# A change to a kernel

A Trainium2 kernel in Tile for eight cores. Each change is traced through the code before it is run; then its result is given, and at the end why.

## The inputs

From the reference program:

~~~python
kernel_name = 'mk_vit_tower_d1_tok_img256_r4_7624f6'
~~~

The reference program's inputs, by name, type and shape, before any split over the cores:

~~~text
x: bfloat16 [4, 64, 64, 64]
L0_tok_conv1_w: bfloat16 [16, 64]
L0_tok_conv1_b: bfloat16 [16]
L0_tok_bn_gamma: bfloat16 [16]
L0_tok_bn_beta: bfloat16 [16]
L0_tok_bn_mean: bfloat16 [16]
L0_tok_bn_var: bfloat16 [16]
L0_tok_conv2_w: bfloat16 [9, 16]
L0_tok_conv2_b: bfloat16 [9]
L0_attn_Wq: bfloat16 [64, 64]
L0_attn_bq: bfloat16 [64]
L0_attn_Wk: bfloat16 [64, 64]
L0_attn_bk: bfloat16 [64]
L0_attn_Wv: bfloat16 [64, 64]
L0_attn_bv: bfloat16 [64]
L0_attn_Wo: bfloat16 [64, 64]
L0_attn_bo: bfloat16 [64]
L0_ffn_gate_w: bfloat16 [64, 8]
L0_ffn_gate_b: bfloat16 [8]
L0_ffn_w1: bfloat16 [8, 64, 256]
L0_ffn_b1: bfloat16 [8, 256]
L0_ffn_w2: bfloat16 [8, 256, 64]
L0_ffn_b2: bfloat16 [8, 64]
~~~

## The kernel

This version passes the check below.

~~~python
import numpy as np
import ml_dtypes
import concourse.bass as bass
import concourse.tile as tile
from concourse import mybir
from concourse.libnrt import PhysicalAddress, logical_to_physical_core_id
from concourse.replica_groups import get_dma_mask_from_physical
F32 = mybir.dt.float32
BF = mybir.dt.bfloat16
AF = mybir.ActivationFunctionType
OP = mybir.AluOpType
AX = mybir.AxisListType
ET = mybir.EngineType
G = [list(range(8))]
BIG = 1.0e30
CAP = 2560
def input_shard_spec():
    return {"x": (("core_a", "core_b"), None, None, None)}
def _route(arm, r):
    me = arm.logical
    p = logical_to_physical_core_id(me - me % 8 + r, arm.node_id_4)
    q = PhysicalAddress.from_phys(p)
    return q.pnc, q.rid, get_dma_mask_from_physical(int(arm) % 128, p)
def _mask_between(arm, src, dst):
    base = arm.logical - arm.logical % 8
    a = logical_to_physical_core_id(base + src, arm.node_id_4)
    b = logical_to_physical_core_id(base + dst, arm.node_id_4)
    return get_dma_mask_from_physical(a, b)
def _consts():
    p = np.arange(128)
    ident = np.eye(128, dtype=np.float32)
    key = (p % 32) * 4 + p // 32
    lt = (key[:, None] < key[None, :]).astype(np.float32)
    bdiag = (p[:, None] // 32 == p[None, :] // 32).astype(np.float32)
    tie = np.zeros((128, 128), np.float32)
    tie[:, 0:8] = 8 - np.arange(8)[None, :]
    tie[0:8, 8:16] = np.eye(8)
    tie[0:8, 16:24] = -BIG * (1 - np.eye(8))
    tie[0, 32] = 1.0
    return np.concatenate([ident, lt, bdiag, tie], axis=1).astype(ml_dtypes.bfloat16)
def kernel(tc, ins, outs):
    nc = tc.nc
    V, S, T, P = nc.vector, nc.scalar, nc.tensor, nc.gpsimd
    mm = T.matmul
    out = outs[0]
    cst_d = nc.inline_tensor(_consts(), name="cst_d")
    before = (np.arange(8)[None, :] < np.arange(8)[:, None]).astype(np.float32)
    bef_d = nc.inline_tensor(before.astype(ml_dtypes.bfloat16), name="bef_d")
    with (
        tc.sbuf_pool(name="sb", bufs=1) as sb,
        tc.sbuf_pool(name="wk", bufs=2) as wk,
        tc.psum_pool(name="ps", bufs=1) as ps,
    ):
        def t(shape, dt, name):
            return sb.tile(shape, dt, name=name)
        def psS():
            return ps.tile([128, 1024], F32, name="Sx", tag="S", bufs=2)
        def psH(shape=(128, 512), dt=F32):
            return ps.tile(list(shape), dt, name="Hx", tag="H", bufs=2)
        UY = [ps.tile([128, 512], F32, name=f"UY{h}") for h in range(2)]
        pid = nc.sync.partition_id()
        xin = ins["x"]
        xc = t([64, 4, 2, 512], BF, "xc")
        xcv = xin[0].rearrange("c (q g r) w -> c q g (r w)", q=4, g=2)
        xo = t([128, 18, 64], BF, "xo")
        V.memset(xo[0:32, 0:1, :], 0.0)
        V.memset(xo[96:128, 17:18, :], 0.0)
        chan = bass.ds((pid % 2) * 32, 32)
        w1row = t([16, 64], BF, "w1row")
        prow = t([1, 5, 16], BF, "prow")
        c2in = t([9, 17], BF, "c2in")
        cst = t([128, 512], BF, "cst")
        S.dma_start(out=cst[:], in_=cst_d[:, :])
        P.dma_start(out=w1row[:], in_=ins["L0_tok_conv1_w"][:, :])
        for k, nm in enumerate(("conv1_b", "bn_gamma", "bn_beta", "bn_mean", "bn_var")):
            P.dma_start(out=prow[:, k, :], in_=ins["L0_tok_" + nm][:].unsqueeze(0))
        nc.sync.dma_start(out=xc[:, :, 0, :], in_=xcv[:, :, 0, :])
        S.dma_start(out=xc[:, :, 1, :], in_=xcv[:, :, 1, :])
        for q in range(4):
            lo, hi = q * 16 - 1, q * 16 + 17
            a, b = max(lo, 0), min(hi, 64)
            nc.sync.dma_start(
                out=xo[q * 32:q * 32 + 32, a - lo:a - lo + b - a, :],
                in_=xin[0, chan, a:b, :])
        P.dma_start(out=c2in[:, 0:16], in_=ins["L0_tok_conv2_w"][:, :])
        P.dma_start(out=c2in[:, 16:17], in_=ins["L0_tok_conv2_b"][:].unsqueeze(1))
        ident = cst[:, 0:128]
        lt = cst[:, 128:256]
        bdiag = cst[:, 256:384]
        tie = cst[:, 384:392]
        def col(v):
            return v[:].unsqueeze(1)
        wqkv = t([64, 3, 64], BF, "wqkv")
        bqkv = t([64, 3, 1], BF, "bqkv")
        for k, nm in enumerate("qkv"):
            S.dma_start(out=wqkv[:, k, :], in_=ins["L0_attn_W" + nm][:, :])
            P.dma_start(out=bqkv[:, k, :], in_=col(ins["L0_attn_b" + nm]))
        wo = t([64, 64], BF, "wo")
        S.dma_start(out=wo[:], in_=ins["L0_attn_Wo"][:, :])
        bo_bc = t([128, 64], BF, "bo_bc")
        P.dma_start(out=bo_bc[:], in_=ins["L0_attn_bo"][:].unsqueeze(0).to_broadcast([128, 64]))
        gw = t([64, 8], BF, "gw")
        P.dma_start(out=gw[:], in_=ins["L0_ffn_gate_w"][:, :])
        gb_bc = t([128, 8], BF, "gb_bc")
        P.dma_start(out=gb_bc[:], in_=ins["L0_ffn_gate_b"][:].unsqueeze(0).to_broadcast([128, 8]))
        w1 = t([128, 8, 256], BF, "w1")
        for h in range(2):
            nc.sync.dma_start(out=w1[64 * h:64 * h + 64], in_=ins["L0_ffn_w1"][:, :, :].rearrange("e d f -> d e f"))
        b1r = t([8, 256], BF, "b1r")
        P.dma_start(out=b1r[:], in_=ins["L0_ffn_b1"][:, :])
        w2 = t([128, 8, 2, 64], BF, "w2")
        for c in range(2):
            S.dma_start(out=w2[:, :, c, :], in_=ins["L0_ffn_w2"][:, c * 128:c * 128 + 128, :].rearrange("e f d -> f e d"))
        b2p = t([64, 64], BF, "b2p")
        P.memset(b2p[:], 0.0)
        P.dma_start(out=b2p[0:8, :], in_=ins["L0_ffn_b2"][:, :])
        bef = t([128, 8], BF, "bef")
        nc.sync.dma_start(out=bef[:], in_=bef_d[bass.ds(pid, 1), :].to_broadcast([128, 8]))
        eps = t([128, 1], F32, "eps")
        V.memset(eps[:], 1e-5)
        one1 = t([1, 1], F32, "one1")
        V.memset(one1[:], 1.0)
        Yt = t([128, 16, 66], BF, "Yt")
        P.memset(Yt[:], 0.0)
        ones = t([128, 128], BF, "ones")
        P.memset(ones[:], 1.0)
        ptr = psH((128, 1024), BF)
        T.transpose(ptr[0:64, 0:16], w1row[:], ident[0:16, 0:16])
        w1T = t([64, 32], BF, "w1T")
        V.memset(w1T[:], 0.0)
        V.tensor_copy(w1T[:, 0:16], ptr[0:64, 0:16])
        pf = t([1, 5, 16], F32, "pf")
        V.tensor_copy(pf[:], prow[:])
        srow = t([1, 16], F32, "srow")
        half = t([1, 16], F32, "half")
        V.memset(half[:], -0.5)
        V.tensor_scalar(srow[:], pf[:, 4, :], 1e-5, None, op0=OP.add)
        P.tensor_tensor(srow[:], srow[:], half[:], op=OP.pow)
        V.tensor_mul(srow[:], srow[:], pf[:, 1, :])
        brow = t([1, 16], F32, "brow")
        V.tensor_sub(brow[:], pf[:, 0, :], pf[:, 3, :])
        V.tensor_mul(brow[:], brow[:], srow[:])
        V.tensor_add(brow[:], brow[:], pf[:, 2, :])
        exprow = t([1, 2, 4, 32], F32, "exprow")
        V.memset(exprow[:], 0.0)
        V.memset(exprow[:, 1, :, 16:17], 1.0)
        V.tensor_copy(exprow[:, 0, :, 0:16], srow[:].unsqueeze(1).to_broadcast([1, 4, 16]))
        V.tensor_copy(exprow[:, 1, :, 0:16], brow[:].unsqueeze(1).to_broadcast([1, 4, 16]))
        psb = psH()
        for k in range(2):
            mm(psb[:, k:k + 1], exprow[:, k, :, :].rearrange("a q o -> a (q o)"), one1[:], start=True, stop=True)
        sbias = t([128, 2], F32, "sbias")
        V.tensor_copy(sbias[:], psb[:, 0:2])
        c2x = t([9, 4, 32], BF, "c2x")
        V.memset(c2x[:], 0.0)
        V.tensor_copy(c2x[:, :, 0:17], c2in[:].unsqueeze(1).to_broadcast([9, 4, 17]))
        pc2 = psH()
        mm(pc2[:, 0:9], c2x[:].rearrange("k q o -> k (q o)"), ident[0:9, 0:9], start=True, stop=True)
        c2s = t([128, 9], F32, "c2s")
        V.tensor_copy(c2s[:], pc2[:, 0:9])
        stat = t([128, 9, 128], BF, "stat")
        V.tensor_tensor(stat[:], c2s[:].unsqueeze(2).to_broadcast([128, 9, 128]),
                        bdiag.unsqueeze(1).to_broadcast([128, 9, 128]), op=OP.mult)
        pconv = psS()
        for g in range(2):
            for q in range(4):
                mm(pconv[q * 32:q * 32 + 32, g * 512:g * 512 + 512], w1T[:], xc[:, q, g, :],
                   start=True, stop=True, tile_position=(0, q * 32))
            S.activation(Yt[:, g * 8:g * 8 + 8, 1:65],
                         pconv[:, g * 512:g * 512 + 512].rearrange("p (r w) -> p r w", w=64),
                         AF.Relu, bias=sbias[:, 1:2], scale=sbias[:, 0:1])
        hps = [UY[0], UY[1]]
        for g in range(4):
            for i in range(3):
                wd = psS()
                for j in range(3):
                    mm(wd[:, j * 256:j * 256 + 256], stat[:, i * 3 + j, :],
                       Yt[:, 4 * g:4 * g + 4, 2 - j:66 - j], start=True, stop=True)
                pr = wk.tile([128, 3, 4, 64], BF, name="pr")
                V.tensor_tensor(pr[:].rearrange("p j r w -> p j (r w)"),
                                xo[:, i + 4 * g:i + 4 * g + 4, :].rearrange("p r w -> p (r w)").unsqueeze(1).to_broadcast([128, 3, 256]),
                                wd[:, 0:768].rearrange("p (j f) -> p j f", j=3), op=OP.mult)
                ho = hps[g // 2][:, (g % 2) * 256:(g % 2) * 256 + 256].rearrange("p (r w) -> p r w", w=64)
                mm(ho, ident, pr[:, 1, :, :], start=(i == 0), stop=False, skip_group_check=True)
                mm(ho[:, :, 1:64], ident, pr[:, 0, :, 0:63], start=False, stop=False, skip_group_check=True)
                mm(ho[:, :, 0:63], ident, pr[:, 2, :, 1:64], start=False, stop=(i == 2), skip_group_check=True)
        h0b = t([128, 16, 64], F32, "h0b")
        xx = t([128, 2, 1024], BF, "xx")
        xk = xx[:, 0, :].rearrange("p (t w) -> p t w", w=64)
        xT = xx[:, 1, :].rearrange("p (u k) -> p u k", k=128)
        V.memset(xk[:, :, 63:64], 1.0)
        def norm_stats(srcs, n, nm, on_act):
            st = wk.tile([128, n, 6], F32, name="st" + nm)
            for k in range(n):
                V.bn_stats(st[:, k, :], srcs(k))
            mean = wk.tile([128, n], F32, name="mean" + nm)
            var = wk.tile([128, n], F32, name="var" + nm)
            d = wk.tile([128, n], F32, name="d" + nm)
            V.tensor_add(mean[:], st[:, :, 1], st[:, :, 4])
            V.tensor_sub(d[:], st[:, :, 1], st[:, :, 4])
            V.tensor_add(var[:], st[:, :, 2], st[:, :, 5])
            V.tensor_mul(d[:], d[:], d[:])
            V.tensor_scalar(d[:], d[:], 0.25, 1e-5, op0=OP.mult, op1=OP.add)
            V.scalar_tensor_tensor(var[:], var[:], 1.0 / 64.0, d[:], op0=OP.mult, op1=OP.add)
            rstd = wk.tile([128, n], F32, name="rstd" + nm)
            P.tensor_tensor(rstd[:], var[:], nhalf[:, 0:n], op=OP.pow)
            nmr = wk.tile([128, n], F32, name="nmr" + nm)
            V.scalar_tensor_tensor(nmr[:], mean[:], -0.5, rstd[:], op0=OP.mult, op1=OP.mult)
            return rstd, nmr
        nhalf = t([128, 16], F32, "nhalf")
        V.memset(nhalf[:], -0.5)
        hv = [hps[k][:].rearrange("p (t w) -> p t w", w=64) for k in range(2)]
        rstd, nmr = norm_stats(lambda k: hps[k // 8][:, (k % 8) * 64:(k % 8) * 64 + 64], 16, "a", True)
        for k in range(16):
            V.tensor_scalar(xk[:, k, 0:63], hv[k // 8][:, k % 8, 0:63], rstd[:, k:k + 1], nmr[:, k:k + 1],
                            op0=OP.mult, op1=OP.add)
        for k in range(2):
            V.tensor_tensor(h0b[:, 8 * k:8 * k + 8, :], hv[k], bo_bc[:].unsqueeze(1).to_broadcast([128, 8, 64]), op=OP.add)
        ptx = psH((128, 1024), BF)
        for u in range(8):
            T.transpose(ptx[:, u * 128:u * 128 + 128], xx[:, 0, u * 128:u * 128 + 128], ident)
        V.tensor_copy(xx[:, 1, :], ptx[:])
        xx2 = t([128, 2, 1024], BF, "xx2")
        with tc.collective(replica_groups=G, shared_outs=[xx2[:]], sems=1, stream="x") as cc:
            for arm in tc.SwitchCoreId([ET.Pool]):
                pnc, rid, msk = _route(arm, arm.logical % 8 ^ 1)
                cc.remote_dma(xx2[:], xx[:], remote_sem=cc.sems[0], pid=pnc, routing_id=rid, dma_engine_mask=msk)
            cc.wait_inc(cc.sems[0], bin(msk).count("1"), acquire=[xx2[:]])
        xkt = [xx[:, 0, :].rearrange("p (t w) -> p t w", w=64), xx2[:, 0, :].rearrange("p (t w) -> p t w", w=64)]
        xTt = [xx[:, 1, :].rearrange("p (u k) -> p u k", k=128), xx2[:, 1, :].rearrange("p (u k) -> p u k", k=128)]
        wf = t([64, 3, 64], F32, "wf")
        wl = t([64, 3], F32, "wl")
        V.tensor_copy(wl[:], wqkv[:, :, 63])
        for k in range(3):
            V.tensor_scalar(wf[:, k, :], wqkv[:, k, :], wl[:, k:k + 1], None, op0=OP.subtract)
        V.tensor_copy(wf[:, 0, 63:64], bqkv[:, 0, :])
        V.tensor_copy(wf[:, 2, 63:64], bqkv[:, 2, :])
        wkm = t([64, 64], F32, "wkm")
        V.tensor_copy(wkm[:], wf[:, 1, :])
        V.tensor_copy(wkm[:, 63:64], bqkv[:, 1, :])
        V.memset(wf[:, 1, 63:64], 0.0)
        wqd = t([64, 2, 64], F32, "wqd")
        V.tensor_copy(wqd[:], wf[:, 0, :].unsqueeze(1).to_broadcast([64, 2, 64]))
        wkd = t([64, 2, 64], F32, "wkd")
        V.tensor_copy(wkd[:], wf[:, 1, :].unsqueeze(1).to_broadcast([64, 2, 64]))
        wvd = t([64, 2, 64], F32, "wvd")
        V.tensor_copy(wvd[:], wf[:, 2, :].unsqueeze(1).to_broadcast([64, 2, 64]))
        wkmd = t([64, 2, 64], F32, "wkmd")
        V.tensor_copy(wkmd[:], wkm[:].unsqueeze(1).to_broadcast([64, 2, 64]))
        e0 = t([64, 1], F32, "e0")
        V.tensor_copy(e0[:], cst[0:64, 416:417])
        pwo = psH((128, 1024), BF)
        T.transpose(pwo[0:64, 0:64], wo[:], ident[0:64, 0:64])
        woT = t([64, 64], F32, "woT")
        V.tensor_copy(woT[:], pwo[0:64, 0:64])
        pw = psH()
        fl = lambda a: a[:].rearrange("d a w -> d (a w)")
        mm(pw[:, 0:128], fl(wqd), fl(wkd), start=True, stop=True)
        mm(pw[:, 128:192], fl(wvd), woT[:], start=True, stop=True)
        mm(pw[:, 192:193], fl(wqd), e0[:], start=True, stop=True)
        mm(pw[:, 193:194], fl(wkmd), e0[:], start=True, stop=True)
        aT = t([128, 128], BF, "aT")
        V.tensor_scalar(aT[:], pw[:, 0:128], 0.125, None, op0=OP.mult)
        wov = t([128, 64], BF, "wov")
        V.tensor_copy(wov[:], pw[:, 128:192])
        mq = t([128, 2], BF, "mq")
        V.tensor_copy(mq[:], pw[:, 192:194])
        gwd = t([64, 8], BF, "gwd")
        V.tensor_copy(gwd[:], gw[:])
        mst = t([128, 8, 256], BF, "mst")
        P.memset(mst[:], 0.0)
        dn = t([8, 16], F32, "dn")
        V.tensor_copy(dn[:], cst[0:8, 392:408])
        b1m = t([8, 8, 256], BF, "b1m")
        for e in range(8):
            P.tensor_scalar(b1m[:, e, :], b1r[:], dn[:, e:e + 1], dn[:, 8 + e:9 + e], op0=OP.mult, op1=OP.add)
        for h in range(2):
            P.tensor_copy(mst[64 * h:64 * h + 8], b1m[:])
        qT = t([128, 16, 128], BF, "qT")
        qTv = qT[:].rearrange("p (u h) k -> p h u k", h=2)
        for n in range(2):
            for h in range(2):
                pq = psH()
                mm(pq[:], aT[64 * h:64 * h + 64, :], xT[64 * h:64 * h + 64, 4 * n:4 * n + 4, :], start=True, stop=True)
                V.tensor_copy(qTv[:, h, 4 * n:4 * n + 4, :], pq[:].rearrange("p (u k) -> p u k", k=128))
        pm = [psH(), psH()]
        for k in range(16):
            h = k % 2
            mm(pm[h][:, (k // 2) * 2:(k // 2) * 2 + 2], xT[64 * h:64 * h + 64, k // 2, :], mq[64 * h:64 * h + 64, :], start=True, stop=True)
        msk2 = t([128, 16, 2], F32, "msk2")
        for h in range(2):
            V.tensor_scalar(msk2[:].rearrange("p (u h) c -> p h u c", h=2)[:, h],
                            pm[h][:, 0:16].rearrange("p (u c) -> p u c", c=2), 0.0, None, op0=OP.not_equal)
        rmask = t([128, 16], F32, "rmask")
        V.tensor_mul(rmask[:], msk2[:, :, 0], msk2[:, :, 1])
        h1 = t([128, 16, 64], F32, "h1")
        ysc = t([128, 16, 64], F32, "ysc")
        oneh = t([128, 16, 8], BF, "oneh")
        prb = t([128, 16], F32, "prb")
        ohp = [t([128, 4, 2, 64], BF, f"ohp{k}") for k in range(2)]
        for o in ohp:
            P.memset(o[:], 0.0)
        def attention(b):
            tiles = slice(4 * b, 4 * b + 4)
            steps = []
            for s in range(2):
                for u in range(0, 8, 2):
                    for h in range(2):
                        steps.append((s, h, (u, u + 1)))
            for n, (s, h, us) in enumerate(steps):
                st = psS()
                for k, u in enumerate(us):
                    mm(st[:, k * 512:k * 512 + 512], xTt[s][64 * h:64 * h + 64, u, :],
                       qT[64 * h:64 * h + 64, tiles, :], start=True, stop=True)
                pt = wk.tile([128, 1024], BF, name="pt", bufs=4)
                S.activation(pt[:], st[:], AF.Exp)
                for k, u in enumerate(us):
                    for q in range(4):
                        for r in range(2):
                            mm(UY[r][:, q * 64:q * 64 + 64],
                               pt[64 * r:64 * r + 64, k * 512 + q * 128:k * 512 + q * 128 + 128],
                               xkt[s][64 * r:64 * r + 64, 2 * u + h, :],
                               start=(n == 0 and k == 0 and q == 0), stop=(n == 15 and k == 1), skip_group_check=True)
        def ffn(b):
            tl = slice(4 * b, 4 * b + 4)
            u = wk.tile([128, 4, 64], F32, name="u")
            V.tensor_copy(u[:].rearrange("p t w -> p (t w)"), UY[0][:, 0:256])
            V.tensor_tensor(u[:].rearrange("p t w -> p (t w)"), u[:].rearrange("p t w -> p (t w)"), UY[1][:, 0:256], op=OP.add)
            rz = wk.tile([128, 4], F32, name="rz")
            V.reciprocal(rz[:], u[:, :, 63])
            V.tensor_mul(rz[:], rz[:], rmask[:, tl])
            un = wk.tile([128, 4, 64], BF, name="un")
            V.tensor_tensor(un[:], u[:], rz[:].unsqueeze(2).to_broadcast([128, 4, 64]), op=OP.mult)
            pt = psH((128, 1024), BF)
            for k in range(2):
                T.transpose(pt[:, k * 128:k * 128 + 128], un[:, 2 * k:2 * k + 2, :].rearrange("p t w -> p (t w)"), ident)
            unT = wk.tile([128, 2, 128], BF, name="unT")
            V.tensor_copy(unT[:].rearrange("p a k -> p (a k)"), pt[:, 0:256])
            pa = [psH(), psH()]
            for k in range(4):
                h = k % 2
                mm(pa[h][:, (k // 2) * 64:(k // 2) * 64 + 64], unT[64 * h:64 * h + 64, k // 2, :], wov[64 * h:64 * h + 64, :], start=True, stop=True)
            for h in range(2):
                sel = lambda a: a[:, 4 * b:4 * b + 4, :].rearrange("p (u h) w -> p h u w", h=2)[:, h]
                V.tensor_tensor(sel(h1), pa[h][:, 0:128].rearrange("p (u w) -> p u w", w=64), sel(h0b), op=OP.add)
            rstd, nmr = norm_stats(lambda k: h1[:, 4 * b + k, :], 4, "b", False)
            x2 = wk.tile([128, 4, 2, 64], BF, name="x2")
            for k in range(4):
                V.tensor_scalar(x2[:, k], h1[:, 4 * b + k, :].unsqueeze(1).to_broadcast([128, 2, 64]),
                                rstd[:, k:k + 1], nmr[:, k:k + 1], op0=OP.mult, op1=OP.add)
            pt = psH((128, 1024), BF)
            for k in range(4):
                T.transpose(pt[:, k * 128:k * 128 + 128], x2[:, k].rearrange("p a w -> p (a w)"), ident)
            x2T = wk.tile([128, 512], BF, name="x2T")
            V.tensor_copy(x2T[:], pt[:, 0:512])
            pg = psH()
            for k in range(4):
                mm(pg[:, k * 8:k * 8 + 8], x2T[0:64, k * 128:k * 128 + 128], gwd[:], start=True, stop=True)
            lg = wk.tile([128, 4, 8], F32, name="lg")
            V.tensor_tensor(lg[:], pg[:, 0:32].rearrange("p (t e) -> p t e", e=8), gb_bc[:].unsqueeze(1).to_broadcast([128, 4, 8]), op=OP.add)
            mx = wk.tile([128, 4], F32, name="mx")
            V.tensor_reduce(mx[:], lg[:], axis=AX.X, op=OP.max)
            lm = wk.tile([128, 4, 8], F32, name="lm")
            V.tensor_tensor(lm[:], lg[:], mx[:].unsqueeze(2).to_broadcast([128, 4, 8]), op=OP.subtract)
            ex = wk.tile([128, 4, 8], F32, name="ex")
            S.activation(ex[:], lm[:], AF.Exp)
            eq = wk.tile([128, 4, 8], F32, name="eq")
            V.scalar_tensor_tensor(eq[:], lm[:], 0.0, tie.unsqueeze(1).to_broadcast([128, 4, 8]), op0=OP.is_equal, op1=OP.mult)
            V.tensor_reduce(mx[:], eq[:], axis=AX.X, op=OP.max)
            V.tensor_tensor(oneh[:, tl, :], eq[:], mx[:].unsqueeze(2).to_broadcast([128, 4, 8]), op=OP.is_equal)
            op_ = ohp[b % 2]
            V.tensor_copy(op_[:, :, :, 0:8], oneh[:, tl, :].unsqueeze(2).to_broadcast([128, 4, 2, 8]))
            sm = wk.tile([128, 4], F32, name="sm")
            V.tensor_reduce(sm[:], ex[:], axis=AX.X, op=OP.add)
            V.reciprocal(prb[:, tl], sm[:])
            pt = psH((128, 1024), BF)
            for k in range(4):
                T.transpose(pt[:, k * 128:k * 128 + 128], op_[:, k].rearrange("p a w -> p (a w)"), ident)
            ohT = wk.tile([128, 512], BF, name="ohT")
            V.tensor_copy(ohT[:], pt[:, 0:512])
            hm = wk.tile([128, 16, 512], BF, name="hm")
            for j in range(16):
                e, c, h = j // 2, j % 2, j % 2
                hs = slice(64 * h, 64 * h + 64)
                ph = psH()
                mm(ph[:], w1[hs, e, c * 128:c * 128 + 128], x2T[hs, :], start=True, stop=False)
                mm(ph[:], mst[hs, e, c * 128:c * 128 + 128], ohT[hs, :], start=False, stop=True)
                V.tensor_scalar(hm[:, j, :], ph[:], 0.0, None, op0=OP.max)
            py = [psH(), psH()]
            for q in range(4):
                for j in range(16):
                    for r in range(2):
                        mm(py[r][:, q * 64:q * 64 + 64], hm[64 * r:64 * r + 64, j, q * 128:q * 128 + 128],
                           w2[64 * r:64 * r + 64, j // 2, j % 2, :], start=(j == 0), stop=(j == 15 and r == 1), skip_group_check=True)
                mm(py[0][:, q * 64:q * 64 + 64], ohT[0:64, q * 128:q * 128 + 128], b2p[:], start=False, stop=True, skip_group_check=True)
            y = wk.tile([128, 4, 64], F32, name="y")
            V.tensor_copy(y[:].rearrange("p t w -> p (t w)"), py[0][:, 0:256])
            V.tensor_tensor(y[:].rearrange("p t w -> p (t w)"), y[:].rearrange("p t w -> p (t w)"), py[1][:, 0:256], op=OP.add)
            V.tensor_tensor(ysc[:, tl, :], y[:], prb[:, tl].unsqueeze(2).to_broadcast([128, 4, 64]), op=OP.mult)
        for b in range(4):
            attention(b)
            ffn(b)
        cum = t([128, 16, 8], F32, "cum")
        V.tensor_copy(cum[:, 0, :], oneh[:, 0, :])
        for k in range(1, 16):
            V.tensor_tensor(cum[:, k, :], cum[:, k - 1, :], oneh[:, k, :], op=OP.add)
        cnt = t([128, 8], BF, "cnt")
        V.tensor_copy(cnt[:], cum[:, 15, :])
        allc = t([128, 8, 8], BF, "allc")
        with tc.collective(replica_groups=G, shared_outs=[allc[:]], sems=1, stream="y") as cc:
            inc = cc.remote_dma_broadcast_einops(allc[:], cnt[:], remote_sem=cc.sems[0], repeat="R p f -> S p R f")
            cc.wait_inc(cc.sems[0], inc, acquire=[allc[:]])
        offs = t([128, 8, 8], BF, "offs")
        V.tensor_tensor(offs[:], allc[:], bef[:].unsqueeze(2).to_broadcast([128, 8, 8]), op=OP.mult)
        pp = psH()
        mm(pp[:, 0:8], lt, cnt[:], start=True, stop=False)
        for r in range(8):
            mm(pp[:, 0:8], ones[:], offs[:, r, :], start=False, stop=(r == 7))
        tot = t([128, 16, 8], F32, "tot")
        V.tensor_tensor(tot[:], cum[:], pp[:, 0:8].unsqueeze(1).to_broadcast([128, 16, 8]), op=OP.add)
        kp = t([128, 16, 8], F32, "kp")
        V.scalar_tensor_tensor(kp[:], tot[:], float(CAP), oneh[:], op0=OP.is_le, op1=OP.mult)
        gate = t([128, 16], F32, "gate")
        V.tensor_reduce(gate[:], kp[:], axis=AX.X, op=OP.add)
        ob = t([128, 16, 64], BF, "ob")
        for k in range(16):
            V.scalar_tensor_tensor(ob[:, k, :], ysc[:, k, :], gate[:, k:k + 1], h1[:, k, :], op0=OP.mult, op1=OP.add)
        every = t([128, 8, 1024], BF, "every")
        obf = ob[:].rearrange("p t w -> p (t w)")
        with tc.collective(replica_groups=G, shared_outs=[every[:]], sems=1, stream="z") as cc:
            for arm in tc.SwitchCoreId([ET.Pool]):
                r = arm.logical % 8
                if r:
                    pnc, rid, msk = _route(arm, 0)
                    cc.remote_dma(every[:, r, :], obf, remote_sem=cc.sems[0], pid=pnc, routing_id=rid, dma_engine_mask=msk)
                else:
                    cc.wait_entry_barrier(synchronizes=[every[:]])
                    P.tensor_copy(every[:, 0, :], obf)
                    cc.wait_inc(cc.sems[0], sum(bin(_mask_between(arm, k, 0)).count("1") for k in range(1, 8)), acquire=[every[:]])
        ov = out.rearrange("b (h c q r) w -> b h q c (r w)", h=2, c=32, q=4)
        ev = every[:].rearrange("p (b h) f -> p b h f", h=2)
        with tc.If(nc.partition_id() == 0):
            for b in range(4):
                for h in range(2):
                    for q in range(4):
                        eng = nc.sync if q % 2 else nc.scalar
                        eng.dma_start(out=ov[b, h, q], in_=ev[q * 32:q * 32 + 32, b, h, :])
~~~

## The check

Each version is built for the chip and then run in the instruction-level simulator with its race detector on. The run must end, and the outputs must be finite and agree with the reference within bounds. A version can fail by a data race, a semaphore race, a deadlock, NaN or inf, wrong values, a read of memory that it has not written, or a refusal by the build. The simulator fills memory that was never written with NaN and refuses most reads of bytes that still belong to an earlier tile. Tile gives a tile its slot at its first write; tiles of one tag take their slots in the order in which the code first writes them, while other ready work may be reordered; a deadlock over slots is found when the kernel is built. The race detector takes semaphore waits and drains, with what follows from them, as order. Queue order serves between TensorE's matmuls and transposes, except in the row-tile case below; on another engine it does not order a compute instruction's write after an earlier compute instruction's read, whatever the distance. It also counts as data races, when nothing orders them, two engines on one PSUM bank and 32-partition quadrant, reads included; two matmuls from different row tiles of one tiling mode into one bank and quadrant; and two Pool instructions in which different Q7 cores both read or both write the same 16 partitions, the cores being counted from each operand's start partition. A wait on an engine's compute instruction covers its earlier compute instructions. Most reads of SBUF or PSUM bytes last written under another tensor's name are refused, padding included.

## Change 1, to the kernel above

~~~diff
--- before.py
+++ after.py
@@ -57,7 +57,7 @@
             return ps.tile([128, 1024], F32, name="Sx", tag="S", bufs=2)
         def psH(shape=(128, 512), dt=F32):
             return ps.tile(list(shape), dt, name="Hx", tag="H", bufs=2)
-        UY = [ps.tile([128, 512], F32, name=f"UY{h}") for h in range(2)]
+        UY = ps.tile([128, 1024], F32, name="UY")
         pid = nc.sync.partition_id()
         xin = ins["x"]
         xc = t([64, 4, 2, 512], BF, "xc")
@@ -169,7 +169,7 @@
             S.activation(Yt[:, g * 8:g * 8 + 8, 1:65],
                          pconv[:, g * 512:g * 512 + 512].rearrange("p (r w) -> p r w", w=64),
                          AF.Relu, bias=sbias[:, 1:2], scale=sbias[:, 0:1])
-        hps = [UY[0], UY[1]]
+        hps = [UY[:, 0:512], UY[:, 512:1024]]
         for g in range(4):
             for i in range(3):
                 wd = psS()
@@ -209,7 +209,7 @@
             return rstd, nmr
         nhalf = t([128, 16], F32, "nhalf")
         V.memset(nhalf[:], -0.5)
-        hv = [hps[k][:].rearrange("p (t w) -> p t w", w=64) for k in range(2)]
+        hv = [hps[k].rearrange("p (t w) -> p t w", w=64) for k in range(2)]
         rstd, nmr = norm_stats(lambda k: hps[k // 8][:, (k % 8) * 64:(k % 8) * 64 + 64], 16, "a", True)
         for k in range(16):
             V.tensor_scalar(xk[:, k, 0:63], hv[k // 8][:, k % 8, 0:63], rstd[:, k:k + 1], nmr[:, k:k + 1],
@@ -261,8 +261,10 @@
         mm(pw[:, 193:194], fl(wkmd), e0[:], start=True, stop=True)
         aT = t([128, 128], BF, "aT")
         V.tensor_scalar(aT[:], pw[:, 0:128], 0.125, None, op0=OP.mult)
-        wov = t([128, 64], BF, "wov")
-        V.tensor_copy(wov[:], pw[:, 128:192])
+        wov = t([128, 65], BF, "wov")
+        V.tensor_copy(wov[:, 0:64], pw[:, 128:192])
+        V.tensor_copy(wov[0:64, 64:65], cst[0:64, 63:64])
+        V.tensor_copy(wov[64:128, 64:65], cst[64:128, 127:128])
         mq = t([128, 2], BF, "mq")
         V.tensor_copy(mq[:], pw[:, 192:194])
         gwd = t([64, 8], BF, "gwd")
@@ -296,110 +298,281 @@
         h1 = t([128, 16, 64], F32, "h1")
         ysc = t([128, 16, 64], F32, "ysc")
         oneh = t([128, 16, 8], BF, "oneh")
-        prb = t([128, 16], F32, "prb")
-        ohp = [t([128, 4, 2, 64], BF, f"ohp{k}") for k in range(2)]
-        for o in ohp:
-            P.memset(o[:], 0.0)
-        def attention(b):
-            tiles = slice(4 * b, 4 * b + 4)
-            steps = []
+        lm = t([128, 16, 8], F32, "lm")
+        ohp = t([128, 16, 2, 64], BF, "ohp")
+        P.memset(ohp[:], 0.0)
+        blocks = [(0, 2), (2, 4), (6, 4), (10, 4), (14, 2)]
+        steps = []
+        for b, (t0, nt) in enumerate(blocks):
+            kt = 8 // nt
+            grp = []
             for s in range(2):
-                for u in range(0, 8, 2):
-                    for h in range(2):
-                        steps.append((s, h, (u, u + 1)))
-            for n, (s, h, us) in enumerate(steps):
-                st = psS()
-                for k, u in enumerate(us):
-                    mm(st[:, k * 512:k * 512 + 512], xTt[s][64 * h:64 * h + 64, u, :],
-                       qT[64 * h:64 * h + 64, tiles, :], start=True, stop=True)
-                pt = wk.tile([128, 1024], BF, name="pt", bufs=4)
-                S.activation(pt[:], st[:], AF.Exp)
-                for k, u in enumerate(us):
-                    for q in range(4):
-                        for r in range(2):
-                            mm(UY[r][:, q * 64:q * 64 + 64],
-                               pt[64 * r:64 * r + 64, k * 512 + q * 128:k * 512 + q * 128 + 128],
-                               xkt[s][64 * r:64 * r + 64, 2 * u + h, :],
-                               start=(n == 0 and k == 0 and q == 0), stop=(n == 15 and k == 1), skip_group_check=True)
-        def ffn(b):
-            tl = slice(4 * b, 4 * b + 4)
-            u = wk.tile([128, 4, 64], F32, name="u")
-            V.tensor_copy(u[:].rearrange("p t w -> p (t w)"), UY[0][:, 0:256])
-            V.tensor_tensor(u[:].rearrange("p t w -> p (t w)"), u[:].rearrange("p t w -> p (t w)"), UY[1][:, 0:256], op=OP.add)
+                for u in range(0, 8, 2 if b == 0 else kt):
+                    if b == 0:
+                        grp.append([(s, h, u + k) for h in range(2) for k in range(2)])
+                    else:
+                        for h in range(2):
+                            grp.append([(s, h, u + k) for k in range(kt)])
+            for n, keys in enumerate(grp):
+                steps.append((b, n, len(grp), keys))
+        NS = len(steps)
+        sts, pts = {}, {}
+        UYv = UY[:].rearrange("p (r c) -> p r c", r=2)
+        def qk_ops(g):
+            b, n, N, keys = steps[g]
+            t0, nt = blocks[b]
+            w = nt * 128
+            st = psS()
+            sts[g] = st
+            def one(k):
+                s, h, u = keys[k]
+                mm(st[:, k * w:k * w + w], xTt[s][64 * h:64 * h + 64, u, :],
+                   qT[64 * h:64 * h + 64, t0:t0 + nt, :], start=True, stop=True)
+            order = range(len(keys))
+            if b == 0:
+                order = [0, 2, 1, 3]
+            return [lambda k=k: one(k) for k in order]
+        def emit_exp(g):
+            pt = wk.tile([128, 1024], BF, name="pt", bufs=5)
+            S.activation(pt[:], sts.pop(g)[:], AF.Exp)
+            pts[g] = pt
+        def emit_pv(g):
+            b, n, N, keys = steps[g]
+            t0, nt = blocks[b]
+            pt = pts.pop(g)
+            for k, (s, h, u) in enumerate(keys):
+                for q in range(nt):
+                    for r in range(2):
+                        c = (k * nt + q) * 128
+                        mm(UYv[:, r, q * 64:q * 64 + 64], pt[64 * r:64 * r + 64, c:c + 128],
+                           xkt[s][64 * r:64 * r + 64, 2 * u + h, :],
+                           start=(n == 0 and k == 0 and q == 0), stop=(n == N - 1 and k == len(keys) - 1),
+                           skip_group_check=True)
+        x2Ts, ohTs, hms = {}, {}, {}
+        def chain(b, fast):
+            t0, nt = blocks[b]
+            tl = slice(t0, t0 + nt)
+            hn = nt // 2
+            E = V if fast else P
+            uc = wk.tile([128, 2, nt * 64], BF, name="uc", tag="uc")
+            V.tensor_copy(uc[:], UYv[:, :, 0:nt * 64])
+            yield
+            pt = psH()
+            for k in range(hn):
+                for r in range(2):
+                    mm(pt[:, k * 128:k * 128 + 128], uc[:, r, k * 128:k * 128 + 128], ident, start=(r == 0), stop=(r == 1))
+            unT = wk.tile([128, hn, 128], BF, name="unT", tag="unT")
+            V.tensor_copy(unT[:].rearrange("p a k -> p (a k)"), pt[:, 0:hn * 128])
+            yield
+            pa = [psH(), psH()]
+            for k in range(nt):
+                h = k % 2
+                mm(pa[h][:, (k // 2) * 65:(k // 2) * 65 + 65], unT[64 * h:64 * h + 64, k // 2, :], wov[64 * h:64 * h + 64, :], start=True, stop=True)
             rz = wk.tile([128, 4], F32, name="rz")
-            V.reciprocal(rz[:], u[:, :, 63])
-            V.tensor_mul(rz[:], rz[:], rmask[:, tl])
-            un = wk.tile([128, 4, 64], BF, name="un")
-            V.tensor_tensor(un[:], u[:], rz[:].unsqueeze(2).to_broadcast([128, 4, 64]), op=OP.mult)
+            rzv = rz[:, 0:nt].rearrange("p (u h) -> p h u", h=2)
+            pav = [pa[h][:, 0:hn * 65].rearrange("p (u w) -> p u w", w=65) for h in range(2)]
+            for h in range(2):
+                V.reciprocal(rzv[:, h], pav[h][:, :, 64])
+            V.tensor_mul(rz[:, 0:nt], rz[:, 0:nt], rmask[:, tl])
+            st = wk.tile([128, 4, 6], F32, name="stb")
+            for k in range(nt):
+                V.scalar_tensor_tensor(h1[:, t0 + k, :], pav[k % 2][:, k // 2, 0:64], rz[:, k:k + 1], h0b[:, t0 + k, :], op0=OP.mult, op1=OP.add)
+            for k in range(nt):
+                V.bn_stats(st[:, k, :], h1[:, t0 + k, :])
+            mean = wk.tile([128, 4], F32, name="meanb")
+            var = wk.tile([128, 4], F32, name="varb")
+            d = wk.tile([128, 4], F32, name="db")
+            rstd = wk.tile([128, 4], F32, name="rstdb")
+            nn = slice(0, nt)
+            E.tensor_tensor(d[:, nn], st[:, nn, 1], st[:, nn, 4], op=OP.subtract)
+            E.tensor_tensor(var[:, nn], st[:, nn, 2], st[:, nn, 5], op=OP.add)
+            E.tensor_tensor(d[:, nn], d[:, nn], d[:, nn], op=OP.mult)
+            E.tensor_scalar(d[:, nn], d[:, nn], 0.25, 1e-5, op0=OP.mult, op1=OP.add)
+            E.tensor_scalar(var[:, nn], var[:, nn], 1.0 / 64.0, None, op0=OP.mult)
+            E.tensor_tensor(var[:, nn], var[:, nn], d[:, nn], op=OP.add)
+            P.tensor_tensor(rstd[:, nn], var[:, nn], nhalf[:, nn], op=OP.pow)
+            E.tensor_tensor(mean[:, nn], st[:, nn, 1], st[:, nn, 4], op=OP.add)
+            E.tensor_scalar(mean[:, nn], mean[:, nn], 0.5, None, op0=OP.mult)
+            x2 = wk.tile([128, 4, 2, 64], BF, name="x2")
+            for k in range(nt):
+                E.tensor_scalar(x2[:, k], h1[:, t0 + k, :].unsqueeze(1).to_broadcast([128, 2, 64]),
+                                mean[:, k:k + 1], rstd[:, k:k + 1], op0=OP.subtract, op1=OP.mult)
+            yield
+            if not fast:
+                yield
+                yield
             pt = psH((128, 1024), BF)
-            for k in range(2):
-                T.transpose(pt[:, k * 128:k * 128 + 128], un[:, 2 * k:2 * k + 2, :].rearrange("p t w -> p (t w)"), ident)
-            unT = wk.tile([128, 2, 128], BF, name="unT")
-            V.tensor_copy(unT[:].rearrange("p a k -> p (a k)"), pt[:, 0:256])
-            pa = [psH(), psH()]
-            for k in range(4):
-                h = k % 2
-                mm(pa[h][:, (k // 2) * 64:(k // 2) * 64 + 64], unT[64 * h:64 * h + 64, k // 2, :], wov[64 * h:64 * h + 64, :], start=True, stop=True)
-            for h in range(2):
-                sel = lambda a: a[:, 4 * b:4 * b + 4, :].rearrange("p (u h) w -> p h u w", h=2)[:, h]
-                V.tensor_tensor(sel(h1), pa[h][:, 0:128].rearrange("p (u w) -> p u w", w=64), sel(h0b), op=OP.add)
-            rstd, nmr = norm_stats(lambda k: h1[:, 4 * b + k, :], 4, "b", False)
-            x2 = wk.tile([128, 4, 2, 64], BF, name="x2")
-            for k in range(4):
-                V.tensor_scalar(x2[:, k], h1[:, 4 * b + k, :].unsqueeze(1).to_broadcast([128, 2, 64]),
-                                rstd[:, k:k + 1], nmr[:, k:k + 1], op0=OP.mult, op1=OP.add)
-            pt = psH((128, 1024), BF)
-            for k in range(4):
+            for k in range(nt):
                 T.transpose(pt[:, k * 128:k * 128 + 128], x2[:, k].rearrange("p a w -> p (a w)"), ident)
-            x2T = wk.tile([128, 512], BF, name="x2T")
-            V.tensor_copy(x2T[:], pt[:, 0:512])
+            x2T = wk.tile([128, 512], BF, name="x2T", bufs=3)
+            x2Ts[b] = x2T
+            V.tensor_copy(x2T[:, 0:nt * 128], pt[:, 0:nt * 128])
+            yield
             pg = psH()
-            for k in range(4):
+            for k in range(nt):
                 mm(pg[:, k * 8:k * 8 + 8], x2T[0:64, k * 128:k * 128 + 128], gwd[:], start=True, stop=True)
             lg = wk.tile([128, 4, 8], F32, name="lg")
-            V.tensor_tensor(lg[:], pg[:, 0:32].rearrange("p (t e) -> p t e", e=8), gb_bc[:].unsqueeze(1).to_broadcast([128, 4, 8]), op=OP.add)
+            V.tensor_tensor(lg[:, nn], pg[:, 0:nt * 8].rearrange("p (t e) -> p t e", e=8), gb_bc[:].unsqueeze(1).to_broadcast([128, nt, 8]), op=OP.add)
             mx = wk.tile([128, 4], F32, name="mx")
-            V.tensor_reduce(mx[:], lg[:], axis=AX.X, op=OP.max)
-            lm = wk.tile([128, 4, 8], F32, name="lm")
-            V.tensor_tensor(lm[:], lg[:], mx[:].unsqueeze(2).to_broadcast([128, 4, 8]), op=OP.subtract)
-            ex = wk.tile([128, 4, 8], F32, name="ex")
-            S.activation(ex[:], lm[:], AF.Exp)
+            V.tensor_reduce(mx[:, nn], lg[:, nn], axis=AX.X, op=OP.max)
+            V.tensor_tensor(lm[:, tl], lg[:, nn], mx[:, nn].unsqueeze(2).to_broadcast([128, nt, 8]), op=OP.subtract)
             eq = wk.tile([128, 4, 8], F32, name="eq")
-            V.scalar_tensor_tensor(eq[:], lm[:], 0.0, tie.unsqueeze(1).to_broadcast([128, 4, 8]), op0=OP.is_equal, op1=OP.mult)
-            V.tensor_reduce(mx[:], eq[:], axis=AX.X, op=OP.max)
-            V.tensor_tensor(oneh[:, tl, :], eq[:], mx[:].unsqueeze(2).to_broadcast([128, 4, 8]), op=OP.is_equal)
-            op_ = ohp[b % 2]
-            V.tensor_copy(op_[:, :, :, 0:8], oneh[:, tl, :].unsqueeze(2).to_broadcast([128, 4, 2, 8]))
-            sm = wk.tile([128, 4], F32, name="sm")
-            V.tensor_reduce(sm[:], ex[:], axis=AX.X, op=OP.add)
-            V.reciprocal(prb[:, tl], sm[:])
+            V.scalar_tensor_tensor(eq[:, nn], lm[:, tl], 0.0, tie.unsqueeze(1).to_broadcast([128, nt, 8]), op0=OP.is_equal, op1=OP.mult)
+            V.tensor_reduce(mx[:, nn], eq[:, nn], axis=AX.X, op=OP.max)
+            V.tensor_tensor(oneh[:, tl, :], eq[:, nn], mx[:, nn].unsqueeze(2).to_broadcast([128, nt, 8]), op=OP.is_equal)
+            V.tensor_copy(ohp[:, tl, :, 0:8], oneh[:, tl, :].unsqueeze(2).to_broadcast([128, nt, 2, 8]))
+            yield
             pt = psH((128, 1024), BF)
-            for k in range(4):
-                T.transpose(pt[:, k * 128:k * 128 + 128], op_[:, k].rearrange("p a w -> p (a w)"), ident)
-            ohT = wk.tile([128, 512], BF, name="ohT")
-            V.tensor_copy(ohT[:], pt[:, 0:512])
-            hm = wk.tile([128, 16, 512], BF, name="hm")
-            for j in range(16):
-                e, c, h = j // 2, j % 2, j % 2
-                hs = slice(64 * h, 64 * h + 64)
-                ph = psH()
-                mm(ph[:], w1[hs, e, c * 128:c * 128 + 128], x2T[hs, :], start=True, stop=False)
-                mm(ph[:], mst[hs, e, c * 128:c * 128 + 128], ohT[hs, :], start=False, stop=True)
-                V.tensor_scalar(hm[:, j, :], ph[:], 0.0, None, op0=OP.max)
-            py = [psH(), psH()]
-            for q in range(4):
+            for k in range(nt):
+                T.transpose(pt[:, k * 128:k * 128 + 128], ohp[:, t0 + k].rearrange("p a w -> p (a w)"), ident)
+            ohT = wk.tile([128, 512], BF, name="ohT", bufs=3)
+            ohTs[b] = ohT
+            V.tensor_copy(ohT[:, 0:nt * 128], pt[:, 0:nt * 128])
+            hms[b] = wk.tile([128, 16, 512], BF, name="hm", bufs=3)
+            yield
+        def chunk_ops(b, j, h, ph):
+            n = blocks[b][1] * 128
+            e, c = j // 2, j % 2
+            hs = slice(64 * h, 64 * h + 64)
+            return [lambda: mm(ph, w1[hs, e, c * 128:c * 128 + 128], x2Ts[b][hs, 0:n], start=True, stop=False),
+                    lambda: mm(ph, mst[hs, e, c * 128:c * 128 + 128], ohTs[b][hs, 0:n], start=False, stop=True)]
+        def w2_ops(b, Y, first):
+            t0, nt = blocks[b]
+            hm = hms[b]
+            for q in range(nt):
+                yc = lambda r: Y[r][:, q * 64:q * 64 + 64]
                 for j in range(16):
                     for r in range(2):
-                        mm(py[r][:, q * 64:q * 64 + 64], hm[64 * r:64 * r + 64, j, q * 128:q * 128 + 128],
-                           w2[64 * r:64 * r + 64, j // 2, j % 2, :], start=(j == 0), stop=(j == 15 and r == 1), skip_group_check=True)
-                mm(py[0][:, q * 64:q * 64 + 64], ohT[0:64, q * 128:q * 128 + 128], b2p[:], start=False, stop=True, skip_group_check=True)
-            y = wk.tile([128, 4, 64], F32, name="y")
-            V.tensor_copy(y[:].rearrange("p t w -> p (t w)"), py[0][:, 0:256])
-            V.tensor_tensor(y[:].rearrange("p t w -> p (t w)"), y[:].rearrange("p t w -> p (t w)"), py[1][:, 0:256], op=OP.add)
-            V.tensor_tensor(ysc[:, tl, :], y[:], prb[:, tl].unsqueeze(2).to_broadcast([128, 4, 64]), op=OP.mult)
-        for b in range(4):
-            attention(b)
-            ffn(b)
+                        mm(yc(r), hm[64 * r:64 * r + 64, j, q * 128:q * 128 + 128], w2[64 * r:64 * r + 64, j // 2, j % 2, :],
+                           start=(j == 0 and first), stop=(j == 15 and r == 1), skip_group_check=True)
+                    if j % 8 == 7:
+                        if j == 15:
+                            mm(yc(0), ohTs[b][0:64, q * 128:q * 128 + 128], b2p[:], start=False, stop=True, skip_group_check=True)
+                        yield
+        def y_evac(b, Y):
+            t0, nt = blocks[b]
+            tl = slice(t0, t0 + nt)
+            y = wk.tile([128, 256], F32, name="y")
+            V.tensor_copy(y[:, 0:nt * 64], Y[0][:, 0:nt * 64])
+            V.tensor_tensor(ysc[:, tl, :].rearrange("p t w -> p (t w)"), y[:, 0:nt * 64], Y[1][:, 0:nt * 64], op=OP.add)
+        with tc.manual_schedule(engines={ET.PE, ET.Activation, ET.DVE, ET.Pool}):
+            chains = []
+            chunks = []
+            ready = []
+            w2gen = None
+            hold = []
+            ycols = [UYv[:, r, 256:512] for r in range(2)]
+            for f in qk_ops(0):
+                f()
+            emit_exp(0)
+            for g in range(NS):
+                b, n, N, keys = steps[g]
+                t0, nt = blocks[b]
+                qs = qk_ops(g + 1) if g + 1 < NS else []
+                hq = steps[g + 1][3][0][1] if g + 1 < NS else 0
+                cs, now = [], []
+                room = 512
+                while chunks and blocks[chunks[0][0]][1] * 128 <= room:
+                    bb, j = chunks.pop(0)
+                    room -= blocks[bb][1] * 128
+                    ph = psH()
+                    now.append((bb, j, ph))
+                    cs += chunk_ops(bb, j, 1 - hq, ph[:, 0:blocks[bb][1] * 128])
+                for k in range(max(len(qs), len(cs))):
+                    if k < len(qs):
+                        qs[k]()
+                    if k < len(cs):
+                        cs[k]()
+                if g + 1 < NS:
+                    emit_exp(g + 1)
+                for bb, j, ph in now:
+                    w = blocks[bb][1] * 128
+                    V.tensor_scalar(hms[bb][:, j, 0:w], ph[:, 0:w], 0.0, None, op0=OP.max)
+                    if j == 15:
+                        ready.append(bb)
+                if n == 0 and b > 0:
+                    emit_pv(g - 1)
+                    c = (b - 1, chain(b - 1, False))
+                    next(c[1])
+                    chains.append(c)
+                elif n >= 2:
+                    if n == 2:
+                        emit_pv(g - 2)
+                    emit_pv(g - 1)
+                for c in list(chains):
+                    if n == 0 and c[0] == b - 1:
+                        continue
+                    try:
+                        next(c[1])
+                    except StopIteration:
+                        chains.remove(c)
+                        chunks += [(c[0], j) for j in range(16)]
+                if w2gen is None and ready and n >= 3 and blocks[ready[0]][1] * 2 <= N - 1 - n and not (ready[0] >= 3):
+                    w2b = ready.pop(0)
+                    w2gen = w2_ops(w2b, ycols, False)
+                if w2gen is not None:
+                    try:
+                        next(w2gen)
+                    except StopIteration:
+                        y_evac(w2b, ycols)
+                        w2gen = None
+            emit_pv(NS - 1)
+            assert w2gen is None, w2gen
+            last = chain(len(blocks) - 1, True)
+            next(last)
+            chains.append((len(blocks) - 1, last))
+            flip = 0
+            def pair(bb, j):
+                w = blocks[bb][1] * 128
+                ph = psS()
+                ops = [chunk_ops(bb, j + h, h, ph[:, h * 512:h * 512 + w]) for h in range(2)]
+                for k in range(2):
+                    for h in range(2):
+                        ops[h][k]()
+                o = hms[bb][:, j:j + 2, 0:w]
+                i = ph[:].rearrange("p (h c) -> p h c", h=2)[:, :, 0:w]
+                return o, i
+            def finish_w2(bb):
+                Y = [psH(), psH()]
+                for _ in w2_ops(bb, Y, True):
+                    pass
+                y_evac(bb, Y)
+            while chains or chunks or ready:
+                for c in list(chains):
+                    try:
+                        next(c[1])
+                    except StopIteration:
+                        chains.remove(c)
+                        chunks += [(c[0], j) for j in range(16)]
+                if ready:
+                    finish_w2(ready.pop(0))
+                for _ in range(2):
+                    if not chunks:
+                        break
+                    bb, j = chunks[0]
+                    del chunks[0]
+                    if j % 2 == 0:
+                        del chunks[0]
+                        o, i = pair(bb, j)
+                    else:
+                        w = blocks[bb][1] * 128
+                        ph = psS()
+                        for f in chunk_ops(bb, j, 0, ph[:, 0:w]):
+                            f()
+                        o, i = hms[bb][:, j, 0:w], ph[:, 0:w]
+                    if flip:
+                        S.activation(o, i, AF.Relu)
+                    else:
+                        V.tensor_scalar(o, i, 0.0, None, op0=OP.max)
+                    flip ^= 1
+                    if j >= 14:
+                        ready.append(bb)
+            ex = t([128, 16, 8], F32, "ex")
+            S.activation(ex[:], lm[:], AF.Exp)
+            sm = t([128, 16], F32, "sm")
+            prb = t([128, 16], F32, "prb")
+            V.tensor_reduce(sm[:], ex[:], axis=AX.X, op=OP.add)
+            V.reciprocal(prb[:], sm[:])
         cum = t([128, 16, 8], F32, "cum")
         V.tensor_copy(cum[:, 0, :], oneh[:, 0, :])
         for k in range(1, 16):
@@ -422,6 +595,7 @@
         V.scalar_tensor_tensor(kp[:], tot[:], float(CAP), oneh[:], op0=OP.is_le, op1=OP.mult)
         gate = t([128, 16], F32, "gate")
         V.tensor_reduce(gate[:], kp[:], axis=AX.X, op=OP.add)
+        V.tensor_mul(gate[:], gate[:], prb[:])
         ob = t([128, 16, 64], BF, "ob")
         for k in range(16):
             V.scalar_tensor_tensor(ob[:, k, :], ysc[:, k, :], gate[:, k:k + 1], h1[:, k, :], op0=OP.mult, op1=OP.add)
~~~

### Trace

1. The hunks, in order.
   - `UY` becomes one `[128, 1024]` F32 PSUM tile (2 banks) instead of two one-bank tiles. `hps` and `hv` become slices of it.
   - `wov` widens to 65 columns and takes two copies from `cst`.
   - `prb` moves, `lm` becomes `[128,16,8]`, and `ohp` becomes one `[128,16,2,64]` tile.
   - `attention`/`ffn` are replaced by blocks of 2,4,4,4,2 tiles, run in `tc.manual_schedule` as `qk_ops`, `emit_exp`, `emit_pv`, `chain`, chunks and `w2_ops`, with a tail.
   - `gate` is multiplied by `prb`.

2. PSUM space. S takes 2 × 2 banks, H takes 2, and UY takes 2, so all eight are used, as before. `hps[1]` starts at byte 2048, a bank boundary, so each convolution output still lies in one bank.

3. Step counts. Block 0 has 2 × 4 = 8 groups of four keys. Blocks 1 to 3 have 16 groups of two. Block 4 has 2·2·2 = 8 groups of four. NS = 64, with starts at g = 0, 8, 24, 40, 56. Every block covers 32 (s,h,u) keys.

4. Does every group get its PV? At n=2 come `emit_pv(g - 2)` and `emit_pv(g - 1)`, then one per step. The last group of a block goes at the next block's n=0, and `emit_pv(NS - 1)` closes block 4. At n=2 the live `pt` tiles are g-2 to g+1, four against five buffers. Each `st` is read by an exp already issued before the slot is wanted again.

5. Row tiles in QK. In block 0, w=256, so k=0,1 (h=0) fall in bank 0 and k=2,3 (h=1) in bank 1. So each bank has one row tile, whatever the order; the code's is 0,2,1,3. Other blocks have a single h per group. In PV, r selects both the row half and the bank. `w2_ops` does the same, and its `b2p` matmul uses rows 0:64 into `yc(0)`. No bank sees two row tiles without an evacuation between.

6. Accumulation bits, the sharpest place. `w2_ops(w2b, ycols, False)` never sets `start`, and it writes columns 256:512 of the UY banks beside an open PV group. The Trainium skill's PSUM page says a first_mm clears the bits of the whole bank, and a later flagless write overwrites where the bit is clear. So each block allows one w2 user, beginning after the PV start and ending before the next one. Does the loop keep that?
   - chain(0) begins at b=1 n=0. Its nexts are uc, unT, x2, two idle, x2T, oneh, ohT, then StopIteration on the ninth, at n=8.
   - Chunks of block 0 (256 wide) go two a step: n=9..15 gives 14, and b=2 n=0 gives the last two. `ready=[0]`.
   - At b=2 n=3: 4 <= 12, so w2 starts, after the PV start issued at n=2. Four yields take n=3..6, and `y_evac` is at n=7. The next PV start is at b=3 n=2.
   - Chunks of block 1 run b=2 n=9..15 (j 0..6) and b=3 n=0..8. At n=8 the test is 8 <= 7, false. In block 4, n=3 gives 8 <= 4, false.

   So UY's upper columns serve exactly one w2, and `assert w2gen is None` holds.

7. DVE against PE on UY banks. `uc` and `y_evac` read banks that PV writes. They are one tile, and Tile serializes two engines on one bank of a tensor. `uc` is copied at n=0, and the next PV start comes at n=2 behind that read.

8. Tail. Entering it, chunks=[(2,15)], ready=[1], chain 3 lacks only its StopIteration, and chain 4 has done `uc`.
   - Trip 1: chunks of 3 are appended, `finish_w2(1)` runs, (2,15) goes as an odd single, then the pair (3,0).
   - Trips 2 to 4: `finish_w2(2)` first, then six more pairs. Trip 5: the pair (3,14).
   - Trip 6: chain 4 ends and `finish_w2(3)` runs. Block 4's eight pairs follow in trips 6 to 9, then its w2.

   In `w2_ops` with `first=True`, each q issues a start in the same bank. By then the earlier q has finished all 16 j and its bias, so cleared bits lose nothing. `pair` puts row half h in bank h.

9. Slots with three buffers. hm3 takes hm0's slot, last read at b=2 n=6. hm4 takes hm1's, read in trip 1 and first rewritten in trip 6. ohT3 is written at b=4 n=7, after w2(0). ohT4 is written in trip 5, after w2(1) in trip 1. x2T4, in trip 3, needs only the chunks of block 1, done at b=3 n=8. H tiles are each evacuated within their own segment; at most two are live together (`pa`, `Y`, two narrow chunks). No slot cycle appears.

10. Arithmetic of the chain. `uc.T @ ident` over r=0,1 sums the two halves transposed. Column 63 of each tile is the denominator and becomes row 63 or 127. `cst[0:64, 63:64]` has its one at 63, and `cst[64:128, 127:128]` at 127, so `wov` column 64 delivers the denominator. `reciprocal` writes all nt columns of `rz` through the h views before the mask multiply. Then h1 = pa·rz + h0b, matching the old normalisation. Rounding U to bf16 twice adds errors near 2^-9, comparable with the old `un`.

11. Statistics on Pool. var = (M2a+M2b)/64 + 0.25d² + 1e-5, mean = half the sum, and x2 = (h1 − mean)·rstd. All operands are in SBUF, start at partition 0 and use SBUF pointer scalars, so the PSUM prohibition for GpSimd is respected and each core keeps its own partitions. Tile supplies the waits.

12. Operand rules and coverage. `scalar_tensor_tensor` for h1 and the adds in `y_evac` have one PSUM tensor each. `pav` strides are F32 reads. Slices `nn` and `0:nt` limit every read to written columns. `lm`, `oneh`, `ysc` and `ohp` are covered by tiles 0-1, 2-5, 6-9, 10-13 and 14-15, and `ohp`'s rest is zeroed. All t0 are even, so tile parity stays k % 2.

13. Gate. `ysc` is now unscaled and `gate` carries `prb`, computed from all of `lm`. The product equals the old one.

14. Space. hm adds 16 KiB per partition, and the other additions are about 10 KiB; a rough sum near 160 KiB stays well under 208 KiB. The body of `manual_schedule` is not printed, and no conclusion rests on it beyond keeping written order.

15. Weighing. Nothing found fails. The riskiest new access is the start-less w2 in columns 256:512 of UY. It is closed by `blocks[ready[0]][1] * 2 <= N - 1 - n`, which admits only block 0, in block 2. The remaining doubt is an unseen builder rule or numeric margin. The forecast is a pass.

Verdict before the run: it passes the check (chance of passing: 80 in 100).

### Result

The version passed the check.

## Why change 1 passed

A near version deadlocked:

~~~text
concourse.bass_interp.DeadlockException: Deadlock detected!
Tile Hx_2196 (needed by I-2198, InstMatmult from kernel.py::370) is waiting for a slot of tag 'H' of pool 'ps' (bufs=2); all of that tag's slots are held by Hx_2188, Hx_2195.
If the tiles on a line above must be live at the same time, raise bufs= for their tag or give some of them another tag.
Core 0, ins I-2199, InstMatmult from kernel.py::370 deadlocked waiting for instruction I-2198, InstMatmult from kernel.py::370 to start in instruction I-2199
Core 0, ins I-2200, InstMatmult from kernel.py::370 deadlocked waiting for instruction I-2198, InstMatmult from kernel.py::370 to start in instruction I-2200
[cut]
~~~

From that version to this one:

~~~diff
--- before.py
+++ after.py
@@ -405,5 +405,5 @@
             for k in range(nt):
                 T.transpose(pt[:, k * 128:k * 128 + 128], x2[:, k].rearrange("p a w -> p (a w)"), ident)
-            x2T = wk.tile([128, 512], BF, name="x2T")
+            x2T = wk.tile([128, 512], BF, name="x2T", bufs=3)
             x2Ts[b] = x2T
             V.tensor_copy(x2T[:, 0:nt * 128], pt[:, 0:nt * 128])
@@ -426,8 +426,8 @@
             for k in range(nt):
                 T.transpose(pt[:, k * 128:k * 128 + 128], ohp[:, t0 + k].rearrange("p a w -> p (a w)"), ident)
-            ohT = wk.tile([128, 512], BF, name="ohT")
+            ohT = wk.tile([128, 512], BF, name="ohT", bufs=3)
             ohTs[b] = ohT
             V.tensor_copy(ohT[:, 0:nt * 128], pt[:, 0:nt * 128])
-            hms[b] = wk.tile([128, 16, 512], BF, name="hm")
+            hms[b] = wk.tile([128, 16, 512], BF, name="hm", bufs=3)
             yield
         def chunk_ops(b, j, h, ph):
@@ -486,10 +486,4 @@
                 if g + 1 < NS:
                     emit_exp(g + 1)
-                for c in list(chains):
-                    try:
-                        next(c[1])
-                    except StopIteration:
-                        chains.remove(c)
-                        chunks += [(c[0], j) for j in range(16)]
                 for bb, j, ph in now:
                     w = blocks[bb][1] * 128
@@ -506,4 +500,12 @@
                         emit_pv(g - 2)
                     emit_pv(g - 1)
+                for c in list(chains):
+                    if n == 0 and c[0] == b - 1:
+                        continue
+                    try:
+                        next(c[1])
+                    except StopIteration:
+                        chains.remove(c)
+                        chunks += [(c[0], j) for j in range(16)]
                 if w2gen is None and ready and n >= 3 and blocks[ready[0]][1] * 2 <= N - 1 - n and not (ready[0] >= 3):
                     w2b = ready.pop(0)
~~~

The easiest place to break is tag H, with only two slots (`tag="H", bufs=2`). In the main loop each chunk takes one by `ph = psH()` and frees it only at `V.tensor_scalar(hms[bb][:, j, 0:w], ph[:, 0:w], 0.0, None, op0=OP.max)`. A chain's third segment takes two more: `pa = [psH(), psH()]`.

In the near version `next(c[1])` stood before that relu. The first step where both meet is block 3, n=2: chunk (1,9) holds one slot, `pa[0]` the other, and `pa[1]` finds none. The chain's DVE work on `pa` is written ahead of the relu that would free the chunk. In written order PE waits for a slot, DVE for PE. The message fits: Hx_2188 and Hx_2195 hold both slots and Hx_2196 is wanted by a matmul. The line it names, `kernel.py::370`, counted from the printed hunk headers, is the one that begins `mm(pa[h][:, (k // 2) * 65`, so Hx_2196 is a `pa` tile. Hx_2195, numbered just before it, is the other `pa` tile, and Hx_2188 is the chunk's `ph`, the only other H tile whose evacuation is not yet written at that point.

In this version the loop `for bb, j, ph in now:` evacuates the chunks first, and the chains advance afterwards, so the DVE queue reaches the relu before anything that needs `pa`. The skip `if n == 0 and c[0] == b - 1:` keeps the chain started in that step from moving twice. The message prints the two-slot limit and the waiting matmuls; the DVE half of the cycle is read from the order of the code. The diff also raises `x2T`, `ohT` and `hm` to `bufs=3`, but those tags are not H and free none of its slots in the printed cycle.

On a chip. No chip run of this version is shown, and a pass in the simulator leaves that open.

The trace in hindsight. Steps 6 and 8 recount exactly: w2 of block 0 yields at block 2, n=3 to 6, and evacuates at n=7; 8 <= 7 and 8 <= 4 keep blocks 1 and later out; the tail holds `(2,15)`.

Step 9 came nearest to the real risk. It wrote that H tiles are "evacuated within their own segment" and that no slot cycle appears, without setting a chunk's `ph` beside `pa` in one loop step. The relu's place before `next(c[1])` is what closes that risk, and no step quotes it.

Step 14 relied on the unprinted `manual_schedule` for keeping written order, and its space sum was rough. The pass settles both doubts that step 15 left, the builder rule and the numeric margin, for the simulator.

To carry over. Where hand-ordered code interleaves several users of a two-slot PSUM tag, list the tiles live at each loop step and check that every evacuation is written before the next user that needs both slots.
